# Splitting the GRU state into kept and new fp16 parts fed separately to the R and Z products, with a precomputed update multiplier on ScalarE

A Trainium2 kernel in raw Bass, reviewed for correctness before it was run.

## The reference

~~~python
import numpy as np
import jax
import jax.numpy as jnp
def _softmax(x, axis=-1):
    return jax.nn.softmax(x, axis=axis)
def _gelu(x):
    return jax.nn.gelu(x, approximate=True)
def _silu(x):
    return jax.nn.silu(x)
def _sigmoid(x):
    return jax.nn.sigmoid(x)
def _layernorm(x, axis=-1, eps=1e-05):
    m = jnp.mean(x, axis=axis, keepdims=True)
    v = jnp.var(x, axis=axis, keepdims=True)
    return (x - m) / jnp.sqrt(v + eps)
def _scatter_add(tgt, idx, src, axis=0):
    return tgt.at[idx].add(src)
def _segment_sum(src, seg, n):
    return jax.ops.segment_sum(src, seg, n)
kernel_name = 'mk_cond_resid_d2_seqx_r2_6880ef'
def setup_inputs(seed: int=0):
    np.random.seed(seed)
    _w = jnp.asarray
    def _rec_inputs():
        import jax
        import jax.numpy as jnp
        _rk = jax.random.key(seed)
        x = -0.000125 + 0.9999 * jax.random.normal(jax.random.fold_in(_rk, 1), (2, 2048, 512), jnp.float32)
        _lenS = 2048 - jax.random.randint(jax.random.fold_in(_rk, 7), (2,), 0, max(1, 2048 // 4) + 1, jnp.int32)
        _lenS2 = 2048 - jax.random.randint(jax.random.fold_in(_rk, 8), (2,), 0, max(1, 2048 // 4) + 1, jnp.int32)
        cond_1024 = 0.00782532 + 1.00527 * jax.random.normal(jax.random.fold_in(_rk, 11), (2, 512), jnp.float32)
        return (x, cond_1024)
    x, cond_1024 = _rec_inputs()
    def _L0_cond_setup():
        import jax, jax.numpy as jnp
        import numpy as np
        INV_SQRT2 = 0.7071067811865476
        key = jax.random.key(seed)
        k1, k2, k3, k4 = jax.random.split(key, 4)
        B, N, d = (8, 2048, 512)
        scale = 1.0 / np.sqrt(d)
        return {'v': jax.random.normal(k1, (B, N, d), dtype=jnp.float32), 'q_pool': jax.random.normal(k2, (B, d), dtype=jnp.float32), 'W1': jax.random.normal(k3, (d, d), dtype=jnp.float32) * scale, 'b1': jnp.zeros((d,), dtype=jnp.float32), 'W2': jax.random.normal(k4, (d, d), dtype=jnp.float32) * scale, 'b2': jnp.zeros((d,), dtype=jnp.float32)}
    _L0_cond_all = _L0_cond_setup()
    _L0_cond_in = {k: v for k, v in _L0_cond_all.items() if k in ('W1', 'b1', 'W2', 'b2')}
    del _L0_cond_all
    def _L1_cond_setup():
        import jax, jax.numpy as jnp
        import numpy as np
        B, T, D_IN, V_IN, E = (64, 128, 512, 512, 512)
        key = jax.random.key(seed)
        ks = jax.random.split(key, 16)
        s = 0.01
        return {'video': jax.random.normal(ks[0], (B, V_IN), jnp.float32), 'seq': jax.random.normal(ks[1], (B, T, D_IN), jnp.float32), 'W_z': jax.random.normal(ks[2], (D_IN, E), jnp.float32) * s, 'U_z': jax.random.normal(ks[3], (E, E), jnp.float32) * s, 'C_z': jax.random.normal(ks[4], (V_IN, E), jnp.float32) * s, 'b_z': jnp.zeros((E,), jnp.float32), 'W_r': jax.random.normal(ks[5], (D_IN, E), jnp.float32) * s, 'U_r': jax.random.normal(ks[6], (E, E), jnp.float32) * s, 'C_r': jax.random.normal(ks[7], (V_IN, E), jnp.float32) * s, 'b_r': jnp.zeros((E,), jnp.float32), 'W': jax.random.normal(ks[8], (D_IN, E), jnp.float32) * s, 'U': jax.random.normal(ks[9], (E, E), jnp.float32) * s, 'C': jax.random.normal(ks[10], (V_IN, E), jnp.float32) * s, 'b': jnp.zeros((E,), jnp.float32)}
    _L1_cond_all = _L1_cond_setup()
    _L1_cond_in = {k: v for k, v in _L1_cond_all.items() if k in ('W_z', 'U_z', 'C_z', 'b_z', 'W_r', 'U_r', 'C_r', 'b_r', 'W', 'U', 'C', 'b')}
    del _L1_cond_all
    return {'x': x, 'cond_1024': cond_1024, 'L0_cond_W1': _L0_cond_in['W1'], 'L0_cond_b1': _L0_cond_in['b1'], 'L0_cond_W2': _L0_cond_in['W2'], 'L0_cond_b2': _L0_cond_in['b2'], 'L1_cond_W_z': _L1_cond_in['W_z'], 'L1_cond_U_z': _L1_cond_in['U_z'], 'L1_cond_C_z': _L1_cond_in['C_z'], 'L1_cond_b_z': _L1_cond_in['b_z'], 'L1_cond_W_r': _L1_cond_in['W_r'], 'L1_cond_U_r': _L1_cond_in['U_r'], 'L1_cond_C_r': _L1_cond_in['C_r'], 'L1_cond_b_r': _L1_cond_in['b_r'], 'L1_cond_W': _L1_cond_in['W'], 'L1_cond_U': _L1_cond_in['U'], 'L1_cond_C': _L1_cond_in['C'], 'L1_cond_b': _L1_cond_in['b']}
def reference(x, cond_1024, L0_cond_W1, L0_cond_b1, L0_cond_W2, L0_cond_b2, L1_cond_W_z, L1_cond_U_z, L1_cond_C_z, L1_cond_b_z, L1_cond_W_r, L1_cond_U_r, L1_cond_C_r, L1_cond_b_r, L1_cond_W, L1_cond_U, L1_cond_C, L1_cond_b):
    import jax
    import jax.numpy as jnp
    def _L0_cond_ref(v, q_pool, W1, b1, W2, b2):
        import jax, jax.numpy as jnp
        import numpy as np
        INV_SQRT2 = 0.7071067811865476
        B, N, d = v.shape
        h = jax.nn.silu(q_pool @ W1.T + b1)
        gate = jax.nn.sigmoid(h @ W2.T + b2)[:, None, :]
        levels = int(np.log2(N))
        a = v
        details = []
        for _ in range(levels):
            e, o = (a[:, 0::2], a[:, 1::2])
            details.append((e - o) * INV_SQRT2)
            a = (e + o) * INV_SQRT2
        a = a * gate
        for dc in reversed(details):
            dc = dc * gate
            e = (a + dc) * INV_SQRT2
            o = (a - dc) * INV_SQRT2
            n = e.shape[1]
            a = jnp.stack([e, o], axis=2).reshape(B, 2 * n, d)
        return v + a
    def _L1_cond_ref(video, seq, W_z, U_z, C_z, b_z, W_r, U_r, C_r, b_r, W, U, C, b):
        import jax, jax.numpy as jnp
        import numpy as np
        B, T, D_IN, V_IN, E = (64, 128, 512, 512, 512)
        vz = video @ C_z + b_z
        vr = video @ C_r + b_r
        vh = video @ C + b
        xz = jnp.einsum('btd,de->bte', seq, W_z)
        xr = jnp.einsum('btd,de->bte', seq, W_r)
        xh = jnp.einsum('btd,de->bte', seq, W)
        def step(h, xs):
            xzt, xrt, xht = xs
            z = jax.nn.sigmoid(xzt + h @ U_z + vz)
            r = jax.nn.sigmoid(xrt + h @ U_r + vr)
            hh = jnp.tanh(xht + r * h @ U + vh)
            h_new = (1.0 - z) * h + z * hh
            return (h_new, h_new)
        h0 = jnp.zeros((seq.shape[0], U.shape[0]), seq.dtype)
        xs = (jnp.swapaxes(xz, 0, 1), jnp.swapaxes(xr, 0, 1), jnp.swapaxes(xh, 0, 1))
        _, out_t = jax.lax.scan(step, h0, xs)
        return jnp.swapaxes(out_t, 0, 1)
    x = x + _L0_cond_ref(x, cond_1024, L0_cond_W1, L0_cond_b1, L0_cond_W2, L0_cond_b2)
    x = x + _L1_cond_ref(cond_1024, x, L1_cond_W_z, L1_cond_U_z, L1_cond_C_z, L1_cond_b_z, L1_cond_W_r, L1_cond_U_r, L1_cond_C_r, L1_cond_b_r, L1_cond_W, L1_cond_U, L1_cond_C, L1_cond_b)
    return x
_drawn_inputs = setup_inputs
def setup_inputs(seed=0):
    import zlib
    import numpy as np
    out = dict(_drawn_inputs(seed))
    spreads = {'L0_cond_b1': (0.0, 0.8),
     'L0_cond_b2': (0.0, 0.8),
     'L1_cond_b_z': (0.0, 0.8),
     'L1_cond_b_r': (0.0, 2.0),
     'L1_cond_b': (0.0, 0.285)}
    factors = {'L1_cond_U_z': 8.0,
     'L1_cond_C_z': 5.675,
     'L1_cond_W_r': 8.0,
     'L1_cond_U_r': 44.177,
     'L1_cond_C_r': 8.0,
     'L1_cond_U': 5.69}
    for name, (base, spread) in spreads.items():
        noise = np.random.default_rng([zlib.crc32(name.encode()), seed]).standard_normal(out[name].shape)
        drawn = base * np.exp(spread * noise) if base else spread * noise
        out[name] = jnp.asarray(drawn.astype(out[name].dtype))
    for name, factor in factors.items():
        out[name] = (out[name] * factor).astype(out[name].dtype)
    return out
~~~

## The kernel before

This version passed the check below.

~~~python
from contextlib import ExitStack
import concourse.bass as bass
from concourse import mybir
ALU = mybir.AluOpType
ACT = mybir.ActivationFunctionType
F32 = mybir.dt.float32
F16 = mybir.dt.float16
I32 = mybir.dt.int32
AX_X = mybir.AxisListType.X
RMAX = bass.bass_isa.ReduceOp.max
P = 128
R, Z, H = 0, 1, 2
H_SCALE = 2.0 ** 13
EXP_MASK = 0x7F800000
def gru_kernel(nc, x, cond, W1, b1, W2, b2, W_z, U_z, C_z, b_z, W_r, U_r, C_r, b_r, W, U, C, b, out):
    B, T, D = x.shape
    K = D // P
    S = K * B
    HC = K // 2
    HS = S // 2
    TB = P // B
    NB = T // TB
    G = 3
    GM = G * K
    UN = K
    PARTS, ADDENDS = 2, 3
    PLAIN = TB // UN - 1 - GM
    assert UN == K and PLAIN > 0
    with ExitStack() as ctx:
        def sb(name, shape, dt=F32):
            return ctx.enter_context(nc.sbuf_tensor(name, shape, dt))
        def psum(name):
            return ctx.enter_context(nc.psum_tensor(name, [P, 512], F32))
        ident = sb("ident", [P, P])
        w_in = sb("w_in", [P, GM, K, P])
        w_stage = sb("w_stage", [P, K, P])
        u_raw = sb("u_raw", [P, G, K, D])
        u_part = sb("u_part", [P, G, PARTS, K, D], F16)
        c_in = sb("c_in", [P, G, K, D])
        mlp_w = sb("mlp_w", [P, 2, K, D])
        mlp_wT = sb("mlp_wT", [P, 2, K, D])
        condT = sb("condT", [P, K, B])
        bias_in = sb("bias_in", [P, 5, K])
        mlp_pre = sb("mlp_pre", [P, 2, S])
        mlp_tanh = sb("mlp_tanh", [P, 2, S])
        mlp_sig = sb("mlp_sig", [P, 2, S])
        hidden = sb("hidden", [P, S])
        gate2 = sb("gate2", [P, S])
        v_raw = sb("v_raw", [P, G, S])
        v_bias = sb("v_bias", [P, GM, B])
        u_max = sb("u_max", [P, G])
        u_all = sb("u_all", [P, G])
        u_lim = sb("u_lim", [P, G])
        u_pow = sb("u_pow", [P, G])
        u_inv = sb("u_inv", [P, G])
        u_scale = sb("u_scale", [P, G])
        pre_scale = sb("pre_scale", [P, G])
        tanh_scale = sb("tanh_scale", [P, G])
        x_tok = sb("x_tok", [P, D])
        y_next = sb("y_next", [P, S, TB])
        y_cur = sb("y_cur", [P, S, TB])
        xp = sb("xp", [P, GM, 2 * TB, B])
        hist = sb("hist", [P, 2 * TB, S])
        oT = sb("oT", [P, S, TB])
        o_tok = sb("o_tok", [P, D])
        h_cur = sb("h_cur", [P, S])
        h_part = sb("h_part", [P, K, PARTS, B], F16)
        rh = sb("rh", [P, S])
        rh_part = sb("rh_part", [P, K, PARTS, B], F16)
        h_neg = sb("h_neg", [P, S])
        th_z = sb("th_z", [P, S])
        keep = sb("keep", [P, S])
        zn = sb("zn", [P, S])
        ps_z, ps_x, ps_o, ps_p = (psum(f"ps_{n}") for n in ("z", "x", "o", "p"))
        pair_r, pair_h = (ctx.enter_context(nc.psum_tensor(f"pair_{n}", [P, 2, 512], F32)) for n in "rh")
        ps_r, ps_h = ([pair[:, hf, :] for hf in range(2)] for pair in (pair_r, pair_h))
        SUM, TANH = 64, 96
        def cols(bank, m0, m1):
            return bank[:, ADDENDS * B * m0:ADDENDS * B * m1].rearrange("p (m a b) -> p m a b", a=ADDENDS, b=B)
        names = ("ld_misc ld_mlp ld_u ld_c ld_w ident_zero ident_ok "
                 "mlp_tr mlp_ev mlp1_mm mlp1_pre mlp1_th mlp1_sig mlp1_h mlp2_mm mlp2_pre mlp2_th mlp2_sig gate_ok "
                 "v_mm v_raw_ok v_ok umax_ok uall_ok upow scale_ok uhi u_ok w_ok "
                 "x_in x_tr y_ok y_copied proj0_mm proj0_ok wst_in proj_mm proj_ok o_sum o_tr o_ev out_st "
                 "seed0 h0_ready r0_mm r1_mm z_mm h0_mm h1_mm r0_sum r1_sum z_sum h0_sum h1_sum r0_th r1_th z_th h0_th h1_th "
                 "rh32_0 rh32_1 rh0 rh1 zn0 zn1 hn0 hn1 hs0 hs1 copied")
        s = {n: ctx.enter_context(nc.semaphore("s_" + n)) for n in names.split()}
        block = ctx.enter_context(nc.Block())
        chunked = lambda w: w.rearrange("(c p) n -> p c n", p=P)
        kb = lambda a: a.rearrange("p (k b) -> p k b", b=B)
        UG, WG, CG = (U_r, U_z, U), (W_r, W_z, W), (C_r, C_z, C)
        half = (slice(0, HS), slice(HS, S))
        BYTES = 16 * B
        @block.sync
        def _(sp):
            for k in range(K):
                sp.dma_start(condT[:, k, :], cond[:, k * P:(k + 1) * P].rearrange("b p -> p b"),
                             allow_slow_non_contiguous=True).then_inc(s["ld_misc"], 16)
            for n, v in enumerate((b1, b2, b_r, b_z, b)):
                sp.dma_start(bias_in[:, n, :], v.rearrange("(c p) -> p c", p=P),
                             allow_slow_non_contiguous=True).then_inc(s["ld_misc"], 16)
            for n, w in enumerate(UG):
                sp.dma_start(u_raw[:, n], chunked(w)).then_inc(s["ld_u"], 16)
            for n, w in enumerate((W1, W2)):
                sp.dma_start(mlp_w[:, n], chunked(w)).then_inc(s["ld_mlp"], 16)
            for n, w in enumerate(WG):
                for m in range(K):
                    sp.dma_start(w_in[:, n * K + m], chunked(w)[:, :, m * P:(m + 1) * P]).then_inc(s["ld_w"], 16)
            for n, w in enumerate(CG):
                sp.dma_start(c_in[:, n], chunked(w)).then_inc(s["ld_c"], 16)
            xb = [x[bb].rearrange("(n t) d -> n t d", t=TB) for bb in range(B)]
            ob = [out[bb].rearrange("(n t) d -> n t d", t=TB) for bb in range(B)]
            def load_x(n):
                for bb in range(B):
                    sp.dma_start(x_tok[bb * TB:(bb + 1) * TB, :], xb[bb][n]).then_inc(s["x_in"], 16)
            def store_out(n):
                for bb in range(B):
                    sp.dma_start(ob[bb][n], o_tok[bb * TB:(bb + 1) * TB, :]).then_inc(s["out_st"], 16)
            load_x(0)
            sp.wait_ge(s["x_tr"], 1)
            load_x(1)
            sp.wait_ge(s["w_ok"], G)
            with sp.Fori(0, NB) as n:
                sp.wait_ge(s["x_tr"], sp.snap(n + 2))
                load_x(sp.snap((n + 2) % NB))
                sp.wait_ge(s["o_ev"], sp.snap(n + 1))
                store_out(sp.snap((n + (NB - 1)) % NB))
                with sp.Fori(0, GM) as i:
                    sp.wait_ge(s["proj_mm"], sp.snap(n * GM + i + 1))
                    sp.dma_start(w_stage[:, :, :], w_in[:, i]).then_inc(s["wst_in"], 16)
            sp.wait_ge(s["o_ev"], NB + 1)
            store_out(NB - 1)
            sp.wait_ge(s["x_in"], BYTES * (NB + 2))
            sp.wait_ge(s["out_st"], BYTES * (NB + 2))
        @block.gpsimd
        def _(pool):
            nc.gpsimd.memset(ident[:, :], 0.0).then_inc(s["ident_zero"], 1)
            pool.wait_ge(s["ident_zero"], 1)
            nc.gpsimd.affine_select(out=ident[:, :], in_=ident[:, :], compare_op=ALU.not_equal, fill=1.0,
                                    base=0, pattern=[[-1, P]], channel_multiplier=1).then_inc(s["ident_ok"], 1)
            pool.wait_ge(s["umax_ok"], G)
            nc.gpsimd.partition_all_reduce(u_all[:, :], u_max[:, :], P, RMAX).then_inc(s["uall_ok"], 1)
        @block.tensor
        def _(pe):
            pe.wait_ge(s["ident_ok"], 1)
            def transpose_block(bank, src):
                for c in range(K):
                    last = nc.tensor.transpose(bank[:, c * P:(c + 1) * P], src(c), ident[:, :])
                return last
            pe.wait_ge(s["ld_mlp"], 32)
            for n in range(2):
                for ki in range(K):
                    i = n * K + ki
                    if i >= 2:
                        pe.wait_ge(s["mlp_ev"], i - 1)
                    transpose_block((ps_x, ps_p)[i % 2],
                                    lambda c: mlp_w[:, n, c, ki * P:(ki + 1) * P]).then_inc(s["mlp_tr"], 1)
            pe.wait_ge(s["ld_misc"], 16 * (5 + K))
            pe.wait_ge(s["mlp_ev"], 2 * K)
            def small_product(bank, col, weight, rhs):
                for m in range(K):
                    for k in range(K):
                        last = nc.tensor.matmul(bank[:, col + m * B:col + (m + 1) * B], weight[:, k, m * P:(m + 1) * P],
                                                rhs[:, k, :], start=(k == 0), stop=(k == K - 1))
                return last
            small_product(ps_o, 0, mlp_wT[:, 0], condT).then_inc(s["mlp1_mm"], 1)
            pe.wait_ge(s["mlp1_h"], 1)
            small_product(ps_o, 0, mlp_wT[:, 1], kb(hidden[:, :])).then_inc(s["mlp2_mm"], 1)
            pe.wait_ge(s["x_in"], BYTES)
            transpose_block(ps_x, lambda c: x_tok[:, c * P:(c + 1) * P]).then_inc(s["x_tr"], 1)
            pe.wait_ge(s["ld_c"], 16 * G)
            for g in range(G):
                last = small_product(ps_p, g * S, c_in[:, g], condT)
            last.then_inc(s["v_mm"], 1)
            def projection(bank, col, weight, k):
                return nc.tensor.matmul(bank[:, col:col + P], weight[:, k, :],
                                        y_next[:, k * B:(k + 1) * B, :].rearrange("p b t -> p (b t)"),
                                        start=(k == 0), stop=(k == K - 1))
            pe.wait_ge(s["w_ok"], G)
            pe.wait_ge(s["y_ok"], 1)
            pe.wait_ge(s["v_raw_ok"], 1)
            pe.wait_ge(s["gate_ok"], 1)
            for g, bank in enumerate((ps_x, ps_o, ps_p)):
                for m in range(K):
                    for k in range(K):
                        last = projection(bank, m * P, w_in[:, g * K + m], k)
                last.then_inc(s["proj0_mm"], 1)
            pe.wait_ge(s["u_ok"], G)
            pe.wait_ge(s["seed0"], G)
            pe.wait_ge(s["h0_ready"], 1)
            def tile_product(bank, m, g, gm, k, parts, first):
                for part in range(PARTS):
                    last = nc.tensor.matmul(cols(bank, m, m + 1)[:, 0, 0:PARTS, :].rearrange("p a b -> p (a b)"),
                                            u_part[:, g, part, k, gm * P:(gm + 1) * P],
                                            parts[:, k, :, :].rearrange("p a b -> p (a b)"),
                                            start=first and part == 0, stop=False, skip_group_check=True)
                return last
            def steps(t0, proj=None, turn=None):
                for u in range(UN):
                    t1 = pe.snap(t0 + (u + 1))
                    for kh in range(2):
                        pe.wait_ge(s[f"hs{kh}"], t1)
                        for mh in range(2):
                            for m in range(HC):
                                for k in range(kh * HC, (kh + 1) * HC):
                                    last = tile_product(ps_r[mh], m, R, mh * HC + m, k, h_part, k == 0 and m == 0)
                            if kh == 1:
                                last.then_inc(s[f"r{mh}_mm"], 1)
                    for m in range(K):
                        for k in range(K):
                            last = tile_product(ps_z, m, Z, m, k, h_part, k == 0 and m == 0)
                    last.then_inc(s["z_mm"], 1)
                    for mh in range(2):
                        for kh in range(2):
                            if mh == 0:
                                pe.wait_ge(s[f"rh{kh}"], t1)
                            for m in range(HC):
                                for k in range(kh * HC, (kh + 1) * HC):
                                    last = tile_product(ps_h[mh], m, H, mh * HC + m, k, rh_part, k == 0 and m == 0)
                        last.then_inc(s[f"h{mh}_mm"], 1)
                    for k in ((0,), (1,), (2, 3), ())[u] if proj is not None else ():
                        if k == 0:
                            pe.wait_ge(s["wst_in"], proj[0])
                            pe.wait_ge(s["y_ok"], proj[1])
                        last = projection(ps_p, 0, w_stage, k)
                        if k == K - 1:
                            last.then_inc(s["proj_mm"], 1)
                    if turn is not None and u == 0:
                        pe.wait_ge(s["x_in"], turn[0])
                        transpose_block(ps_x, lambda c: x_tok[:, c * P:(c + 1) * P]).then_inc(s["x_tr"], 1)
                    if turn is not None and u == 1:
                        put_out(turn[1])
            def put_out(nb):
                pe.wait_ge(s["o_sum"], nb)
                transpose_block(ps_o, lambda c: oT[:, c * B:(c + 1) * B, :].rearrange("p b t -> p (b t)"))\
                    .then_inc(s["o_tr"], 1)
            with pe.Fori(0, NB) as n:
                nb = pe.snap(n + 1)
                steps(pe.snap(n * TB), turn=(pe.snap(n * BYTES + 2 * BYTES), nb))
                y_count = pe.snap(n + 2)
                with pe.Fori(0, GM) as i:
                    steps(pe.snap(n * TB + i * UN + UN), proj=(pe.snap((n * GM + i + 1) * 16), y_count))
                with pe.Fori(0, PLAIN) as i:
                    steps(pe.snap(n * TB + i * UN + (1 + GM) * UN))
            put_out(NB + 1)
        @block.scalar
        def _(act):
            A = nc.scalar.activation
            act.sem_inc(s["out_st"], BYTES)
            for n, nm in enumerate(("mlp1", "mlp2")):
                act.wait_ge(s[nm + "_pre"], 1)
                A(mlp_tanh[:, n, :], mlp_pre[:, n, :], ACT.Tanh, scale=0.5).then_inc(s[nm + "_th"], 1)
            act.wait_ge(s["scale_ok"], 1)
            for g in range(G):
                A(u_part[:, g, 0], u_raw[:, g], ACT.Copy, scale=u_scale[:, g:g + 1]).then_inc(s["uhi"], 1)
            def seed(banks, g, at):
                src = xp[:, g * K:(g + 1) * K, at, :]
                if g == Z:
                    return A(cols(banks, 0, K)[:, :, ADDENDS - 1, :], src, ACT.Copy)
                to = banks[:, :, 0:ADDENDS * HS].rearrange("p h (m a b) -> p h m a b", a=ADDENDS, b=B)
                return A(to[:, :, :, ADDENDS - 1, :], src.rearrange("p (h m) b -> p h m b", h=2), ACT.Copy)
            act.wait_ge(s["proj0_ok"], 2 * G)
            for g, banks in ((R, pair_r), (Z, ps_z), (H, pair_h)):
                seed(banks, g, 0).then_inc(s["seed0"], 1)
            scale_reg = [act.alloc_register(f"tanh_scale_{g}") for g in range(G)]
            for g in range(G):
                act.reg_load(scale_reg[g], tanh_scale[0:1, g:g + 1].bitcast(I32))
            def tanh(to, bank, g, n, wait, t1, done):
                act.wait_ge(s[wait], t1)
                A(to, bank[:, SUM:SUM + n], ACT.Tanh, scale=scale_reg[g]).then_inc(s[done], 1)
            def steps(t0, ring, turn=None):
                for u in range(UN):
                    t1 = act.snap(t0 + (u + 1))
                    nxt = act.snap(ring + (u + 1) if u < UN - 1 else (ring + UN) % (2 * TB))
                    for hf in range(2):
                        tanh(ps_r[hf][:, TANH:TANH + HS], ps_r[hf], R, HS, f"r{hf}_sum", t1, f"r{hf}_th")
                    tanh(th_z[:, :], ps_z, Z, S, "z_sum", t1, "z_th")
                    seed(pair_r, R, nxt)
                    seed(ps_z, Z, nxt)
                    for hf in range(2):
                        tanh(ps_h[hf][:, TANH:TANH + HS], ps_h[hf], H, HS, f"h{hf}_sum", t1, f"h{hf}_th")
                    act.wait_ge(s["hn1"], t1)
                    seed(pair_h, H, nxt)
                    A(h_neg[:, :], h_cur[:, :], ACT.Copy, scale=-0.5)
                    A(hist[:, ring + u, :], h_cur[:, :], ACT.Copy).then_inc(s["copied"], 1)
                    if turn is not None and u == 1:
                        act.wait_ge(s["o_sum"], turn)
                        A(y_cur[:, :, :], y_next[:, :, :], ACT.Copy).then_inc(s["y_copied"], 1)
                    if turn is not None and u == 2:
                        put_out(turn)
            def put_out(nb):
                act.wait_ge(s["o_tr"], nb)
                act.wait_ge(s["out_st"], nb * BYTES if isinstance(nb, int) else act.snap(nb * BYTES))
                A(o_tok[:, :], ps_o[:, :], ACT.Copy).then_inc(s["o_ev"], 1)
            with act.Fori(0, NB) as n:
                steps(act.snap(n * TB), act.snap((n % 2) * TB), act.snap(n + 1))
                with act.Fori(0, TB // UN - 1) as i:
                    steps(act.snap(n * TB + i * UN + UN), act.snap((n % 2) * TB + i * UN + UN))
            put_out(NB + 1)
        @block.vector
        def _(dve):
            V = nc.vector
            dve.wait_ge(s["ld_u"], 16 * G)
            for g in range(G):
                V.tensor_reduce(u_max[:, g:g + 1], u_raw[:, g].rearrange("p k n -> p (k n)"), AX_X, ALU.max,
                                apply_absolute_value=True).then_inc(s["umax_ok"], 1)
            dve.wait_ge(s["uall_ok"], 1)
            V.tensor_scalar(u_lim[:, :], u_all[:, :], 1e-20, 1e20, ALU.max, ALU.min).then_inc(s["upow"], 1)
            dve.wait_ge(s["upow"], 1)
            V.tensor_scalar(u_pow[:, :].bitcast(I32), u_lim[:, :].bitcast(I32), EXP_MASK, None,
                            ALU.bitwise_and).then_inc(s["upow"], 1)
            dve.wait_ge(s["upow"], 2)
            V.tensor_scalar(u_inv[:, :].bitcast(I32), u_pow[:, :].bitcast(I32), EXP_MASK, None,
                            ALU.bitwise_xor).then_inc(s["upow"], 1)
            for g in range(G):
                V.tensor_scalar(tanh_scale[:, g:g + 1], u_pow[:, g:g + 1], 2.0 ** -28, None, ALU.mult)
            dve.wait_ge(s["upow"], 3)
            for g in range(G):
                V.tensor_scalar(pre_scale[:, g:g + 1], u_inv[:, g:g + 1], 2.0 ** (27 if g == H else 26), None, ALU.mult)
            V.tensor_scalar(u_scale[:, :], u_inv[:, :], 2.0 ** 13, None, ALU.mult).then_inc(s["scale_ok"], 1)
            dve.wait_ge(s["ld_w"], 16 * GM)
            dve.wait_ge(s["scale_ok"], 1)
            for g in range(G):
                wg = w_in[:, g * K:(g + 1) * K].rearrange("p m k n -> p (m k n)")
                V.tensor_scalar(wg, wg, pre_scale[:, g:g + 1], None, ALU.mult).then_inc(s["w_ok"], 1)
            for i in range(2 * K):
                dve.wait_ge(s["mlp_tr"], i + 1)
                V.tensor_copy(mlp_wT[:, i // K, i % K, :], (ps_x, ps_p)[i % 2][:, :]).then_inc(s["mlp_ev"], 1)
            dve.wait_ge(s["ld_misc"], 16 * (5 + K))
            def bcast(v):
                return v.unsqueeze(2).broadcast_to([P, K, B])
            for n, nm in enumerate(("mlp1", "mlp2")):
                dve.wait_ge(s[nm + "_mm"], 1)
                V.tensor_tensor(kb(mlp_pre[:, n, :]), kb(ps_o[:, 0:S]), bcast(bias_in[:, n, :]),
                                ALU.add).then_inc(s[nm + "_pre"], 1)
                dve.wait_ge(s[nm + "_th"], 1)
                V.tensor_scalar(mlp_sig[:, n, :], mlp_tanh[:, n, :], 0.5, 0.5, ALU.mult, ALU.add).then_inc(s[nm + "_sig"], 1)
                dve.wait_ge(s[nm + "_sig"], 1)
                if n == 0:
                    dve.wait_ge(s["mlp1_pre"], 1)
                    V.tensor_tensor(hidden[:, :], mlp_pre[:, 0, :], mlp_sig[:, 0, :], ALU.mult).then_inc(s["mlp1_h"], 1)
                else:
                    V.tensor_scalar(gate2[:, :], mlp_sig[:, 1, :], 2.0, None, ALU.add).then_inc(s["gate_ok"], 1)
            dve.wait_ge(s["gate_ok"], 1)
            def make_y(nb):
                dve.wait_ge(s["x_tr"], nb)
                V.tensor_tensor(y_next[:, :, :], ps_x[:, :].rearrange("p (c t) -> p c t", t=TB),
                                gate2[:, :].unsqueeze(2).broadcast_to([P, S, TB]), ALU.mult).then_inc(s["y_ok"], 1)
            make_y(1)
            dve.wait_ge(s["v_mm"], 1)
            for g in range(G):
                last = V.tensor_tensor(kb(v_raw[:, g, :]), kb(ps_p[:, g * S:(g + 1) * S]), bcast(bias_in[:, 2 + g, :]), ALU.add)
            last.then_inc(s["v_raw_ok"], 1)
            dve.wait_ge(s["v_raw_ok"], 1)
            for g in range(G):
                last = V.tensor_scalar(v_bias[:, g * K:(g + 1) * K, :], kb(v_raw[:, g, :]), pre_scale[:, g:g + 1], None, ALU.mult)
            last.then_inc(s["v_ok"], 1)
            for g in range(G):
                dve.wait_ge(s["uhi"], g + 1)
                flat = lambda a: a.rearrange("p k n -> p (k n)")
                V.scalar_tensor_tensor(flat(u_part[:, g, 1]), flat(u_raw[:, g]), u_scale[:, g:g + 1],
                                       flat(u_part[:, g, 0]), ALU.mult, ALU.subtract).then_inc(s["u_ok"], 1)
            dve.wait_ge(s["v_ok"], 1)
            for g, bank in enumerate((ps_x, ps_o, ps_p)):
                dve.wait_ge(s["proj0_mm"], g + 1)
                src = bank[:, :].rearrange("p (m b t) -> p m t b", b=B, t=TB)
                for bb in range(B):
                    V.tensor_tensor(xp[:, g * K:(g + 1) * K, 0:TB, bb], src[:, :, :, bb],
                                    v_bias[:, g * K:(g + 1) * K, bb:bb + 1].broadcast_to([P, K, TB]),
                                    ALU.add).then_inc(s["proj0_ok"], 1)
            V.memset(h_cur[:, :], 0.0)
            V.memset(h_neg[:, :], 0.0)
            V.memset(hist[:, TB:2 * TB, :], 0.0)
            V.memset(y_cur[:, :, :], 0.0)
            V.memset(h_part[:, 0:HC], 0.0).then_inc(s["hs0"], 1)
            V.memset(h_part[:, HC:K], 0.0).then_inc(s["hs1"], 1)
            V.memset(xp[:, :, TB:2 * TB, :], 0.0).then_inc(s["h0_ready"], 1)
            dve.wait_ge(s["h0_ready"], 1)
            dve.sem_inc(s["proj_mm"], 1)
            def total(bank, m, done):
                return V.tensor_reduce(bank[:, SUM:SUM + m * B].rearrange("p (m b) -> p m b", b=B),
                                       cols(bank, 0, m).rearrange("p m a b -> p m b a"), AX_X, ALU.add).then_inc(s[done], 1)
            def step(t1):
                kc = (slice(0, HC), slice(HC, K))
                def gated_high(hf):
                    dve.wait_ge(s[f"r{hf}_th"], t1)
                    V.scalar_tensor_tensor(rh_part[:, kc[hf], 0, :], kb(ps_r[hf][:, TANH:TANH + HS]), 1.0,
                                           kb(h_cur[:, half[hf]]), ALU.add, ALU.mult)
                def gated_full(hf):
                    V.scalar_tensor_tensor(rh[:, half[hf]], ps_r[hf][:, TANH:TANH + HS], 1.0, h_cur[:, half[hf]],
                                           ALU.add, ALU.mult).then_inc(s[f"rh32_{hf}"], 1)
                def gated_low(hf):
                    dve.wait_ge(s[f"rh32_{hf}"], t1)
                    V.tensor_tensor(rh_part[:, kc[hf], 1, :], kb(rh[:, half[hf]]), rh_part[:, kc[hf], 0, :],
                                    ALU.subtract).then_inc(s[f"rh{hf}"], 1)
                for hf in range(2):
                    dve.wait_ge(s[f"r{hf}_mm"], t1)
                    total(ps_r[hf], HC, f"r{hf}_sum")
                gated_high(0)
                gated_full(0)
                gated_high(1)
                gated_low(0)
                gated_full(1)
                gated_low(1)
                dve.wait_ge(s["z_mm"], t1)
                total(ps_z, K, "z_sum")
                dve.wait_ge(s["z_th"], t1)
                V.scalar_tensor_tensor(keep[:, :], th_z[:, :], 1.0, h_neg[:, :], ALU.subtract, ALU.mult)
                def take_new(hf):
                    dve.wait_ge(s[f"h{hf}_th"], t1)
                    V.scalar_tensor_tensor(zn[:, half[hf]], th_z[:, half[hf]], 1.0, ps_h[hf][:, TANH:TANH + HS],
                                           ALU.add, ALU.mult).then_inc(s[f"zn{hf}"], 1)
                def new_state(hf):
                    dve.wait_ge(s[f"zn{hf}"], t1)
                    c = half[hf]
                    V.scalar_tensor_tensor(h_part[:, kc[hf], 0, :], kb(zn[:, c]), H_SCALE / 2, kb(keep[:, c]), ALU.mult, ALU.add)
                    V.scalar_tensor_tensor(h_cur[:, c], zn[:, c], H_SCALE / 2, keep[:, c],
                                           ALU.mult, ALU.add).then_inc(s[f"hn{hf}"], 1)
                def low_part(hf):
                    dve.wait_ge(s[f"hn{hf}"], t1)
                    V.tensor_tensor(h_part[:, kc[hf], 1, :], kb(h_cur[:, half[hf]]), h_part[:, kc[hf], 0, :],
                                    ALU.subtract).then_inc(s[f"hs{hf}"], 1)
                dve.wait_ge(s["h0_mm"], t1)
                total(ps_h[0], HC, "h0_sum")
                take_new(0)
                dve.wait_ge(s["h1_mm"], t1)
                total(ps_h[1], HC, "h1_sum")
                new_state(0)
                take_new(1)
                low_part(0)
                new_state(1)
                low_part(1)
            def store_projection(count, i, ring):
                dve.wait_ge(s["proj_mm"], count)
                V.tensor_tensor(xp[:, i, bass.ds(ring, TB), :].rearrange("p t b -> p b t"),
                                ps_p[:, 0:P].rearrange("p (b t) -> p b t", t=TB),
                                v_bias[:, i, :].unsqueeze(2).broadcast_to([P, B, TB]), ALU.add).then_inc(s["proj_ok"], 1)
            def make_out(ring):
                V.scalar_tensor_tensor(oT[:, :, :], hist[:, bass.ds(ring, TB), :].rearrange("p t c -> p c t"), 1.0 / H_SCALE,
                                       y_cur[:, :, :], ALU.mult, ALU.add).then_inc(s["o_sum"], 1)
            def steps(t0, proj=None, turn=None):
                for u in range(UN):
                    step(dve.snap(t0 + (u + 1)))
                    if proj is not None and u == 2:
                        store_projection(*proj)
                    if turn is not None and u == 0:
                        make_out(turn[0])
                    if turn is not None and u == 2:
                        dve.wait_ge(s["y_copied"], turn[1])
                        make_y(turn[2])
            with dve.Fori(0, NB) as n:
                other = dve.snap(((n + 1) % 2) * TB)
                steps(dve.snap(n * TB), turn=(other, dve.snap(n + 1), dve.snap(n + 2)))
                with dve.Fori(0, GM) as i:
                    steps(dve.snap(n * TB + i * UN + UN), proj=(dve.snap(n * GM + i + 2), i, other))
                with dve.Fori(0, PLAIN) as i:
                    steps(dve.snap(n * TB + i * UN + (1 + GM) * UN))
            dve.wait_ge(s["copied"], T)
            make_out((NB - 1) % 2 * TB)
_INS = ["x", "cond_1024", "L0_cond_W1", "L0_cond_b1", "L0_cond_W2", "L0_cond_b2",
        "L1_cond_W_z", "L1_cond_U_z", "L1_cond_C_z", "L1_cond_b_z",
        "L1_cond_W_r", "L1_cond_U_r", "L1_cond_C_r", "L1_cond_b_r",
        "L1_cond_W", "L1_cond_U", "L1_cond_C", "L1_cond_b"]
def kernel(**inputs):
    import numpy as _np
    import concourse.bacc as _bacc
    from concourse import mybir as _mybir
    from concourse.bass_utils import run_bass_kernel_spmd as _run
    nc = _bacc.Bacc("TRN2", target_bir_lowering=False, num_devices=1)
    arrays, args = {}, []
    for name in _INS:
        a = _np.ascontiguousarray(inputs[name])
        arrays[f"in_{name}"] = a
        args.append(nc.dram_tensor(f"in_{name}", a.shape, _mybir.dt.from_np(a.dtype), kind="ExternalInput").ap())
    shape = inputs["x"].shape
    args.append(nc.dram_tensor("out_dram", shape, _mybir.dt.float32, kind="ExternalOutput").ap())
    gru_kernel(nc, *args)
    r = _run(nc, [arrays], core_ids=[0])
    return r.results[0]["out_dram"]
~~~

## The change

The change shortens the path from the candidate tanh to the next step's matmuls. The scaled state is no longer summed before it is split. The kept term (1-z)h and the new term z·tanh each go to TensorE as a high and a low fp16 part, so R and Z take four moving parts plus the seed and the final reduction adds five columns. ScalarE prepares `z_mul` = 8192·z ahead of time, the kept parts are built while TensorE still works on H, and the fp32 `h_cur` is formed last, off the critical path.

~~~diff
--- before.py
+++ after.py
@@ -22,9 +22,11 @@
     NB = T // TB
     G = 3
     GM = G * K
     UN = K
-    PARTS, ADDENDS = 2, 3
+    PARTS = 2
+    ADDENDS = (2 * PARTS + 1, 2 * PARTS + 1, PARTS + 1)
+    KEEP, NEW = 0, PARTS
     PLAIN = TB // UN - 1 - GM
     assert UN == K and PLAIN > 0
     with ExitStack() as ctx:
         def sb(name, shape, dt=F32):
@@ -63,27 +65,29 @@
         hist = sb("hist", [P, 2 * TB, S])
         oT = sb("oT", [P, S, TB])
         o_tok = sb("o_tok", [P, D])
         h_cur = sb("h_cur", [P, S])
-        h_part = sb("h_part", [P, K, PARTS, B], F16)
+        h_part = sb("h_part", [P, K, 2 * PARTS, B], F16)
         rh = sb("rh", [P, S])
         rh_part = sb("rh_part", [P, K, PARTS, B], F16)
         h_neg = sb("h_neg", [P, S])
         th_z = sb("th_z", [P, S])
         keep = sb("keep", [P, S])
+        z_mul = sb("z_mul", [P, S])
         zn = sb("zn", [P, S])
         ps_z, ps_x, ps_o, ps_p = (psum(f"ps_{n}") for n in ("z", "x", "o", "p"))
         pair_r, pair_h = (ctx.enter_context(nc.psum_tensor(f"pair_{n}", [P, 2, 512], F32)) for n in "rh")
         ps_r, ps_h = ([pair[:, hf, :] for hf in range(2)] for pair in (pair_r, pair_h))
         SUM, TANH = 64, 96
-        def cols(bank, m0, m1):
-            return bank[:, ADDENDS * B * m0:ADDENDS * B * m1].rearrange("p (m a b) -> p m a b", a=ADDENDS, b=B)
+        def cols(bank, g, m0, m1):
+            a = ADDENDS[g]
+            return bank[:, a * B * m0:a * B * m1].rearrange("p (m a b) -> p m a b", a=a, b=B)
         names = ("ld_misc ld_mlp ld_u ld_c ld_w ident_zero ident_ok "
                  "mlp_tr mlp_ev mlp1_mm mlp1_pre mlp1_th mlp1_sig mlp1_h mlp2_mm mlp2_pre mlp2_th mlp2_sig gate_ok "
                  "v_mm v_raw_ok v_ok umax_ok uall_ok upow scale_ok uhi u_ok w_ok "
                  "x_in x_tr y_ok y_copied proj0_mm proj0_ok wst_in proj_mm proj_ok o_sum o_tr o_ev out_st "
-                 "seed0 h0_ready r0_mm r1_mm z_mm h0_mm h1_mm r0_sum r1_sum z_sum h0_sum h1_sum r0_th r1_th z_th h0_th h1_th "
-                 "rh32_0 rh32_1 rh0 rh1 zn0 zn1 hn0 hn1 hs0 hs1 copied")
+                 "seed0 h0_ready r0_mm r1_mm z_mm z_mul h0_mm h1_mm r0_sum r1_sum z_sum h0_sum h1_sum r0_th r1_th z_th h0_th h1_th "
+                 "rh32_0 rh32_1 rh0 rh1 keep_ok zn0 zn1 h_ok hs0 hs1 copied")
         s = {n: ctx.enter_context(nc.semaphore("s_" + n)) for n in names.split()}
         block = ctx.enter_context(nc.Block())
         chunked = lambda w: w.rearrange("(c p) n -> p c n", p=P)
         kb = lambda a: a.rearrange("p (k b) -> p k b", b=B)
@@ -188,9 +192,9 @@
             pe.wait_ge(s["seed0"], G)
             pe.wait_ge(s["h0_ready"], 1)
             def tile_product(bank, m, g, gm, k, parts, first):
                 for part in range(PARTS):
-                    last = nc.tensor.matmul(cols(bank, m, m + 1)[:, 0, 0:PARTS, :].rearrange("p a b -> p (a b)"),
+                    last = nc.tensor.matmul(cols(bank, g, m, m + 1)[:, 0, 0:ADDENDS[g] - 1, :].rearrange("p a b -> p (a b)"),
                                             u_part[:, g, part, k, gm * P:(gm + 1) * P],
                                             parts[:, k, :, :].rearrange("p a b -> p (a b)"),
                                             start=first and part == 0, stop=False, skip_group_check=True)
                 return last
@@ -254,11 +258,12 @@
                 A(u_part[:, g, 0], u_raw[:, g], ACT.Copy, scale=u_scale[:, g:g + 1]).then_inc(s["uhi"], 1)
             def seed(banks, g, at):
                 src = xp[:, g * K:(g + 1) * K, at, :]
                 if g == Z:
-                    return A(cols(banks, 0, K)[:, :, ADDENDS - 1, :], src, ACT.Copy)
-                to = banks[:, :, 0:ADDENDS * HS].rearrange("p h (m a b) -> p h m a b", a=ADDENDS, b=B)
-                return A(to[:, :, :, ADDENDS - 1, :], src.rearrange("p (h m) b -> p h m b", h=2), ACT.Copy)
+                    return A(cols(banks, Z, 0, K)[:, :, ADDENDS[Z] - 1, :], src, ACT.Copy)
+                a = ADDENDS[g]
+                to = banks[:, :, 0:a * HS].rearrange("p h (m a b) -> p h m a b", a=a, b=B)
+                return A(to[:, :, :, a - 1, :], src.rearrange("p (h m) b -> p h m b", h=2), ACT.Copy)
             act.wait_ge(s["proj0_ok"], 2 * G)
             for g, banks in ((R, pair_r), (Z, ps_z), (H, pair_h)):
                 seed(banks, g, 0).then_inc(s["seed0"], 1)
             scale_reg = [act.alloc_register(f"tanh_scale_{g}") for g in range(G)]
@@ -273,13 +278,14 @@
                     nxt = act.snap(ring + (u + 1) if u < UN - 1 else (ring + UN) % (2 * TB))
                     for hf in range(2):
                         tanh(ps_r[hf][:, TANH:TANH + HS], ps_r[hf], R, HS, f"r{hf}_sum", t1, f"r{hf}_th")
                     tanh(th_z[:, :], ps_z, Z, S, "z_sum", t1, "z_th")
+                    A(z_mul[:, :], th_z[:, :], ACT.Copy, scale=H_SCALE / 2, bias=H_SCALE / 2).then_inc(s["z_mul"], 1)
                     seed(pair_r, R, nxt)
                     seed(ps_z, Z, nxt)
                     for hf in range(2):
                         tanh(ps_h[hf][:, TANH:TANH + HS], ps_h[hf], H, HS, f"h{hf}_sum", t1, f"h{hf}_th")
-                    act.wait_ge(s["hn1"], t1)
+                    act.wait_ge(s["h_ok"], t1)
                     seed(pair_h, H, nxt)
                     A(h_neg[:, :], h_cur[:, :], ACT.Copy, scale=-0.5)
                     A(hist[:, ring + u, :], h_cur[:, :], ACT.Copy).then_inc(s["copied"], 1)
                     if turn is not None and u == 1:
@@ -375,11 +381,11 @@
             V.memset(h_part[:, HC:K], 0.0).then_inc(s["hs1"], 1)
             V.memset(xp[:, :, TB:2 * TB, :], 0.0).then_inc(s["h0_ready"], 1)
             dve.wait_ge(s["h0_ready"], 1)
             dve.sem_inc(s["proj_mm"], 1)
-            def total(bank, m, done):
+            def total(bank, g, m, done):
                 return V.tensor_reduce(bank[:, SUM:SUM + m * B].rearrange("p (m b) -> p m b", b=B),
-                                       cols(bank, 0, m).rearrange("p m a b -> p m b a"), AX_X, ALU.add).then_inc(s[done], 1)
+                                       cols(bank, g, 0, m).rearrange("p m a b -> p m b a"), AX_X, ALU.add).then_inc(s[done], 1)
             def step(t1):
                 kc = (slice(0, HC), slice(HC, K))
                 def gated_high(hf):
                     dve.wait_ge(s[f"r{hf}_th"], t1)
@@ -393,43 +399,45 @@
                     V.tensor_tensor(rh_part[:, kc[hf], 1, :], kb(rh[:, half[hf]]), rh_part[:, kc[hf], 0, :],
                                     ALU.subtract).then_inc(s[f"rh{hf}"], 1)
                 for hf in range(2):
                     dve.wait_ge(s[f"r{hf}_mm"], t1)
-                    total(ps_r[hf], HC, f"r{hf}_sum")
+                    total(ps_r[hf], R, HC, f"r{hf}_sum")
                 gated_high(0)
                 gated_full(0)
                 gated_high(1)
                 gated_low(0)
                 gated_full(1)
                 gated_low(1)
                 dve.wait_ge(s["z_mm"], t1)
-                total(ps_z, K, "z_sum")
+                total(ps_z, Z, K, "z_sum")
                 dve.wait_ge(s["z_th"], t1)
-                V.scalar_tensor_tensor(keep[:, :], th_z[:, :], 1.0, h_neg[:, :], ALU.subtract, ALU.mult)
-                def take_new(hf):
+                V.scalar_tensor_tensor(keep[:, :], th_z[:, :], 1.0, h_neg[:, :], ALU.subtract, ALU.mult).then_inc(s["keep_ok"], 1)
+                def keep_parts():
+                    V.scalar_tensor_tensor(h_part[:, :, KEEP, :], kb(th_z[:, :]), 1.0, kb(h_neg[:, :]), ALU.subtract, ALU.mult)
+                    dve.wait_ge(s["keep_ok"], t1)
+                    V.tensor_tensor(h_part[:, :, KEEP + 1, :], kb(keep[:, :]), h_part[:, :, KEEP, :], ALU.subtract)
+                def new_full(hf):
                     dve.wait_ge(s[f"h{hf}_th"], t1)
-                    V.scalar_tensor_tensor(zn[:, half[hf]], th_z[:, half[hf]], 1.0, ps_h[hf][:, TANH:TANH + HS],
-                                           ALU.add, ALU.mult).then_inc(s[f"zn{hf}"], 1)
-                def new_state(hf):
+                    V.tensor_tensor(zn[:, half[hf]], z_mul[:, half[hf]], ps_h[hf][:, TANH:TANH + HS],
+                                    ALU.mult).then_inc(s[f"zn{hf}"], 1)
+                def new_high(hf):
+                    V.tensor_tensor(h_part[:, kc[hf], NEW, :], kb(z_mul[:, half[hf]]), kb(ps_h[hf][:, TANH:TANH + HS]), ALU.mult)
+                def new_low(hf):
                     dve.wait_ge(s[f"zn{hf}"], t1)
-                    c = half[hf]
-                    V.scalar_tensor_tensor(h_part[:, kc[hf], 0, :], kb(zn[:, c]), H_SCALE / 2, kb(keep[:, c]), ALU.mult, ALU.add)
-                    V.scalar_tensor_tensor(h_cur[:, c], zn[:, c], H_SCALE / 2, keep[:, c],
-                                           ALU.mult, ALU.add).then_inc(s[f"hn{hf}"], 1)
-                def low_part(hf):
-                    dve.wait_ge(s[f"hn{hf}"], t1)
-                    V.tensor_tensor(h_part[:, kc[hf], 1, :], kb(h_cur[:, half[hf]]), h_part[:, kc[hf], 0, :],
+                    V.tensor_tensor(h_part[:, kc[hf], NEW + 1, :], kb(zn[:, half[hf]]), h_part[:, kc[hf], NEW, :],
                                     ALU.subtract).then_inc(s[f"hs{hf}"], 1)
                 dve.wait_ge(s["h0_mm"], t1)
-                total(ps_h[0], HC, "h0_sum")
-                take_new(0)
+                total(ps_h[0], H, HC, "h0_sum")
+                keep_parts()
+                new_full(0)
+                new_high(0)
                 dve.wait_ge(s["h1_mm"], t1)
-                total(ps_h[1], HC, "h1_sum")
-                new_state(0)
-                take_new(1)
-                low_part(0)
-                new_state(1)
-                low_part(1)
+                total(ps_h[1], H, HC, "h1_sum")
+                new_low(0)
+                new_full(1)
+                new_high(1)
+                new_low(1)
+                V.tensor_tensor(h_cur[:, :], keep[:, :], zn[:, :], ALU.add).then_inc(s["h_ok"], 1)
             def store_projection(count, i, ring):
                 dve.wait_ge(s["proj_mm"], count)
                 V.tensor_tensor(xp[:, i, bass.ds(ring, TB), :].rearrange("p t b -> p b t"),
                                 ps_p[:, 0:P].rearrange("p (b t) -> p b t", t=TB),
~~~

## The check

The check is the build for the chip, then a run in the instruction-level simulator with its race detector on. The run must end, and the outputs must be finite and agree with the reference within bounds. The ways it can end:

A. it passes
B. a data race: two accesses to the same memory (SBUF, PSUM or DRAM) that nothing orders, a PSUM bank conflict among them
C. a semaphore race: a wait that different increments can meet, or an increment or clear that is not ordered with a wait and can change what the wait sees
D. deadlock or hang: instructions wait on each other for ever, whether the build finds the cycle, the simulator stops, or the run times out
E. NaN or inf turns up in an output or on the way
F. wrong values: finite, but they differ from the reference by more than the check allows
G. a read of memory that was never written or still holds another tile's data, or an access out of bounds
H. the build refuses the kernel: no space, an operand or instruction that the hardware rules do not allow, or a check of the builder such as low-precision accumulation
I. the chip stops the program with an error

## The review, before the run

**Shapes and PSUM layout: safe.** With K=4, B=2 and HC=2, R uses 5·2·2 = 20 columns per bank, Z 40 and H 12, all below SUM=64. Moving operands are 8 columns (`h_part`) and 4 (`rh_part`), matching `0:ADDENDS[g] - 1`. Seeds land in column group `a - 1`, which no matmul writes. Each bank still gets one `start`, at k=0, m=0, part 0.

**Initialisation and space: safe.** The memsets of `h_part[:, 0:HC]` and `[:, HC:K]` cover all four parts. Added SBUF is under 100 bytes per partition.

**Numerics: safe.** `keep` and `zn` are each at most 8192 in magnitude, inside fp16. Each low part is an fp32 residual. `z_mul` = 4096·th + 4096 replaces (th+1)·4096. `bias` and `scale` are immediates of a Copy.

**Counts: safe.** `keep_ok`, `h_ok`, `zn*` and `hs*` rise by one per step. `t1` is t+1, and `hs*` start at 1 from the memsets. `s["z_mul"]` is never waited on, which is harmless. No wait cycle appears: `h_ok` needs `h1_th`, which ScalarE issues before it waits on `h_ok`.

**Cross-engine order: safe.**
- `z_mul` reaches VectorE through the later `h0_th` on ScalarE.
- `h_neg` is rewritten only after `h_ok`, which follows `keep_parts`.
- `h_part` is rewritten after `h0_mm`, by which time TensorE has finished R and Z.
- The R and Z seeds precede `h0_th`, hence `hs0`, hence the next matmuls.
- `h_cur` is read next step after `r0_th`, which ScalarE issues after `wait_ge(s["h_ok"], t1)`.
- ScalarE seeds `pair_h` only after VectorE's last read of it.

**Same-engine order: doubtful.** The Trainium skill's VectorE page says a consecutive read-after-write on that engine is not made safe by the drain; a semaphore is the usual fix. The old kernel follows this everywhere. `gated_high` writes without an increment, `gated_full` comes after it and increments `rh32`, and `gated_low` waits on that. Old `new_state` likewise wrote the high part before the `h_cur` instruction that raised `hn`. One increment on the later instruction covered both writes. The change reverses that order:

1. `keep_parts`: `keep` raises `keep_ok`, and only then is `h_part[:, :, KEEP, :]` written, with no increment. The next instruction waits on `keep_ok` and reads `h_part[:, :, KEEP, :]`. In step 0, `keep_ok` can be 1 before the KEEP write has even begun. The wait covers `keep` alone.
2. `new_full(1)`, `new_high(1)`, `new_low(1)`: `zn1` belongs to `new_full`, the instruction before `new_high`. `new_low` reads `h_part[:, kc[hf], NEW, :]` with nothing proving that `new_high` has landed.
3. Half 0 has the same fault. `total(ps_h[1], ...)` sits between, but VectorE does not wait on its `h1_sum`.
4. ScalarE: `tanh(th_z[:, :], ...)` raises `z_th`, and the very next ScalarE instruction, `A(z_mul[:, :], th_z[:, :], ...)`, reads `th_z` with no ScalarE wait on `z_th`. The old ScalarE program never read SBUF that it had just written.

No other engine closes these by a round trip. For example, between the KEEP write and its read there is only `wait_ge(s["keep_ok"], t1)`. All four recur every step from step 0, and in program order `th_z` into `z_mul` comes first.

The remaining way to pass is a detector that treats one engine's program order as completion order. The old code argues against that, since it spends same-engine waits on a latency-critical loop (`rh32_*`, `zn*`, `hn*`) and throughout setup. If it did pass, the values would be right.

Least trusted: the high/low residual pairs in `keep_parts` and `new_low`, together with `z_mul` reading `th_z`. A repair puts each high write before the incrementing full write, and adds a ScalarE wait on `z_th`.

A 0.15, B 0.79, C 0.01, D 0.01, E 0.005, F 0.015, G 0.005, H 0.01, I 0.005

Forecast: B.

## The result

The version failed with a data race.

~~~text
RaceCondition: Single-core race (core 0)
READ(th_z) without proper synchronization with prior op WRITE(th_z) which is Activation instruction #11, but this READ is only synchronized with Activation instructions through #10.
Prior Instruction I-1671 : ACT Activation wait:S[s_z_sum]>=R[Activation_tmp_1664] out=[dt.float32@th_z_set:[[8, 128], [1, 8]]] in=[dt.float32@ps_z_set+64:[[512, 128], [1, 8]], 0, R[Activation_tanh_scale_1], 0] func=ActivationFunctionType.Tanh  update:S[s_z_th]++1
Current Instruction I-1672 : ACT Activation out=[dt.float32@z_mul_set:[[8, 128], [1, 8]]] in=[dt.float32@th_z_set:[[8, 128], [1, 8]], 4096, 4096, 0] func=ActivationFunctionType.Copy  update:S[s_z_mul]++1
~~~

## The repair

A later version passed the same check. Against the failing version:

~~~diff
--- before.py
+++ after.py
@@ -85,7 +85,7 @@
                  "mlp_tr mlp_ev mlp1_mm mlp1_pre mlp1_th mlp1_sig mlp1_h mlp2_mm mlp2_pre mlp2_th mlp2_sig gate_ok "
                  "v_mm v_raw_ok v_ok umax_ok uall_ok upow scale_ok uhi u_ok w_ok "
                  "x_in x_tr y_ok y_copied proj0_mm proj0_ok wst_in proj_mm proj_ok o_sum o_tr o_ev out_st "
-                 "seed0 h0_ready r0_mm r1_mm z_mm z_mul h0_mm h1_mm r0_sum r1_sum z_sum h0_sum h1_sum r0_th r1_th z_th h0_th h1_th "
+                 "seed0 h0_ready r0_mm r1_mm z_mm h0_mm h1_mm r0_sum r1_sum z_sum h0_sum h1_sum r0_th r1_th z_th h0_th h1_th "
                  "rh32_0 rh32_1 rh0 rh1 keep_ok zn0 zn1 h_ok hs0 hs1 copied")
         s = {n: ctx.enter_context(nc.semaphore("s_" + n)) for n in names.split()}
         block = ctx.enter_context(nc.Block())
@@ -279,9 +279,10 @@
                     for hf in range(2):
                         tanh(ps_r[hf][:, TANH:TANH + HS], ps_r[hf], R, HS, f"r{hf}_sum", t1, f"r{hf}_th")
                     tanh(th_z[:, :], ps_z, Z, S, "z_sum", t1, "z_th")
-                    A(z_mul[:, :], th_z[:, :], ACT.Copy, scale=H_SCALE / 2, bias=H_SCALE / 2).then_inc(s["z_mul"], 1)
                     seed(pair_r, R, nxt)
                     seed(ps_z, Z, nxt)
+                    act.wait_ge(s["z_th"], t1)
+                    A(z_mul[:, :], th_z[:, :], ACT.Copy, scale=H_SCALE / 2, bias=H_SCALE / 2)
                     for hf in range(2):
                         tanh(ps_h[hf][:, TANH:TANH + HS], ps_h[hf], H, HS, f"h{hf}_sum", t1, f"h{hf}_th")
                     act.wait_ge(s["h_ok"], t1)
@@ -410,31 +411,28 @@
                 dve.wait_ge(s["z_mm"], t1)
                 total(ps_z, Z, K, "z_sum")
                 dve.wait_ge(s["z_th"], t1)
+                V.scalar_tensor_tensor(h_part[:, :, KEEP, :], kb(th_z[:, :]), 1.0, kb(h_neg[:, :]), ALU.subtract, ALU.mult)
                 V.scalar_tensor_tensor(keep[:, :], th_z[:, :], 1.0, h_neg[:, :], ALU.subtract, ALU.mult).then_inc(s["keep_ok"], 1)
-                def keep_parts():
-                    V.scalar_tensor_tensor(h_part[:, :, KEEP, :], kb(th_z[:, :]), 1.0, kb(h_neg[:, :]), ALU.subtract, ALU.mult)
+                def keep_low():
                     dve.wait_ge(s["keep_ok"], t1)
                     V.tensor_tensor(h_part[:, :, KEEP + 1, :], kb(keep[:, :]), h_part[:, :, KEEP, :], ALU.subtract)
-                def new_full(hf):
+                def new_high_full(hf):
                     dve.wait_ge(s[f"h{hf}_th"], t1)
-                    V.tensor_tensor(zn[:, half[hf]], z_mul[:, half[hf]], ps_h[hf][:, TANH:TANH + HS],
-                                    ALU.mult).then_inc(s[f"zn{hf}"], 1)
-                def new_high(hf):
-                    V.tensor_tensor(h_part[:, kc[hf], NEW, :], kb(z_mul[:, half[hf]]), kb(ps_h[hf][:, TANH:TANH + HS]), ALU.mult)
+                    n = ps_h[hf][:, TANH:TANH + HS]
+                    V.tensor_tensor(h_part[:, kc[hf], NEW, :], kb(z_mul[:, half[hf]]), kb(n), ALU.mult)
+                    V.tensor_tensor(zn[:, half[hf]], z_mul[:, half[hf]], n, ALU.mult).then_inc(s[f"zn{hf}"], 1)
                 def new_low(hf):
                     dve.wait_ge(s[f"zn{hf}"], t1)
                     V.tensor_tensor(h_part[:, kc[hf], NEW + 1, :], kb(zn[:, half[hf]]), h_part[:, kc[hf], NEW, :],
                                     ALU.subtract).then_inc(s[f"hs{hf}"], 1)
                 dve.wait_ge(s["h0_mm"], t1)
                 total(ps_h[0], H, HC, "h0_sum")
-                keep_parts()
-                new_full(0)
-                new_high(0)
+                keep_low()
+                new_high_full(0)
                 dve.wait_ge(s["h1_mm"], t1)
                 total(ps_h[1], H, HC, "h1_sum")
                 new_low(0)
-                new_full(1)
-                new_high(1)
+                new_high_full(1)
                 new_low(1)
                 V.tensor_tensor(h_cur[:, :], keep[:, :], zn[:, :], ALU.add).then_inc(s["h_ok"], 1)
             def store_projection(count, i, ring):
~~~

## Which parts matter

Each of these was run through the same check:

- only the part of the repair at lines 282 to 285 (from `A(z_mul[:, :], th_z[:, :], ACT.Copy, scale=H_SCALE / 2, bias=H_SCALE /`) of the failing version: failed with a data race ("RaceCondition: Single-core race (core 0) / READ(h_part) without proper synchronization with prior op WRITE(h_part) which is DVE instruction #65, but this READ is only synchronized with DVE instructions through #63. / Prior Instruction I-2187 : DVE TensorScalarPtr out=[dt.float16@h_part_set:[[32, 128], [8, 4], [1, 2]]] in=[dt.float32@th_z_set:[[8, 128], [1, 8]], 1, dt.float32@h_neg_set:[[8, 128], [1, 8]]] op0=AluOpType.subtract reverse0=False op1=AluOpType.mult reverse1=False apply_transpose=False is_tensor_scalar_addr=False is_scalar_tensor_tensor=True i")
- the repair without its part at lines 88 to 88 (from `"seed0 h0_ready r0_mm r1_mm z_mm z_mul h0_mm h1_mm r0_sum r1_sum z_sum`) of the failing version: passed the check

## Why

**The reported fault.** In each unrolled step ScalarE issues `tanh(th_z[:, :], ps_z, Z, S, "z_sum", t1, "z_th")` and directly after it `A(z_mul[:, :], th_z[:, :], ACT.Copy, ...)`. The first writes `th_z`, the second reads it, and ScalarE does not wait on `z_th` between them. Only VectorE waits on that semaphore.

**The message's numbers fit step 0.** ScalarE first issues 2 MLP tanhs, 3 `u_part` copies and 3 seeds, which makes 8 Activations. The R tanhs are then 9 and 10, and the Z tanh is 11.

ScalarE knows of number 10 only by a round trip. VectorE's `gated_high(1)` waits on `r1_th`, VectorE later raises `z_sum`, and the Z tanh waits on `z_sum`. Nothing tells ScalarE that number 11 itself is complete. That gives "synchronized with Activation instructions through #10".

**A second fault behind it.** With only the ScalarE part repaired, the check still failed with a data race, now on `h_part`, naming DVE write #65 and synchronisation through #63.

Counting VectorE instructions gives 53 before the loop. In step 0, `keep` is 63, `total(ps_h[0], ...)` is 64 and the KEEP write in `keep_parts` is 65. `dve.wait_ge(s["keep_ok"], t1)` stands after that write, but `keep_ok` was raised by 63, so the wait proves nothing about 65. The next instruction reads `h_part[:, :, KEEP, :]`.

By reading, `new_low` has the same shape. `zn0` and `zn1` are raised by `new_full`, while the NEW part is written by the later `new_high`. The printed runs do not report those two reads separately.

**What the repair does.**
- `act.wait_ge(s["z_th"], t1)` before the `z_mul` Copy makes ScalarE wait for its own tanh to complete. This is real ordering and it removes the first report. Placing the Copy after the two seeds puts other work in front of the wait. Whether the wait alone, without the move, passes was not run.
- The KEEP write now stands before `keep`, which raises `keep_ok`. The wait in `keep_low` therefore covers both writes.
- `new_high_full` writes the NEW high part first and `zn` second, with the increment on the second. The wait in `new_low` covers both.

These reorderings restore the pattern of the old `new_state`: an unsignalled write, then a signalled one, then the wait. They cure the fault rather than silence the check, because the wait now counts an instruction issued after the write being read.

**What has nothing to do with it.** Deleting `z_mul` from the semaphore list does not matter, since the repair without that part passed. No wait ever used that semaphore. Nothing in the runs blames the five-addend layout, the seeds, the `cols` change or moving the `h_cur` sum to the end. All of them stand unchanged in the passing version.

**Not settled.** The ScalarE part alone is insufficient. The VectorE part alone was not run, but it leaves the two ScalarE lines of the first report as they were. Whether the KEEP reordering would pass without the NEW reordering was not run.

## On a chip

Probably yes, as silently wrong values: the Trainium skill's VectorE page reports measured stale reads on trn2 when an op reads what the op just before it wrote with no semaphore, and the KEEP read and `new_low(1)` come close to that form: each waits first, but on an increment older than the write it reads. For the ScalarE pair the page measures only an accumulator output used as the next op's `scale`, so harm there is an inference. One intervening VectorE op removed the effect in those measurements, so `new_low(0)`, which has one op, `total(ps_h[1], ...)`, in between, may escape; no chip run is shown.

## The review in hindsight

The review was right in letter and cause. The deciding step was to ask, for each same-engine read, which instruction raised the awaited semaphore, and to compare that with the old order in `new_state`, where the increment sat on the later write.

Its item 4 is the reported pair, and it said that "in program order `th_z` into `z_mul` comes first", as the message showed. Its item 1 is the race that appeared once ScalarE alone was repaired. Items 2 and 3 rest on the same reasoning but were not reported separately by any run shown.

The repair it sketched, each high write before the incrementing full write plus a ScalarE wait on `z_th`, matches the version that passed. No real flaw stands out.

## What to carry to other kernels

When compute instructions within one engine are split or reordered in a raw kernel, check for every read which instruction raises the semaphore it waits on, and that the write being read comes no later than that instruction. A wait on an earlier increment of the same engine says nothing about a write issued after it. When work moves to another engine, check that a value that engine both produces and consumes has a wait there that proves the write complete, directly or by a round trip through another engine, or an explicit drain between the two, even if a different engine already waits on the same semaphore. Repairing the first reported race may only uncover the next, so look for the same pattern across the whole change.
